# Attention phase: spreading the early query and key loads over the first steps, and sharing the fill of the constant key rows between two engines

A Trainium2 kernel in raw Bass, reviewed for correctness before it was run.

## The reference

~~~python
import numpy as np
import jax
import jax.numpy as jnp
def _softmax(x, axis=-1):
    return jax.nn.softmax(x, axis=axis)
def _gelu(x):
    return jax.nn.gelu(x, approximate=True)
def _silu(x):
    return jax.nn.silu(x)
def _sigmoid(x):
    return jax.nn.sigmoid(x)
def _layernorm(x, axis=-1, eps=1e-05):
    m = jnp.mean(x, axis=axis, keepdims=True)
    v = jnp.var(x, axis=axis, keepdims=True)
    return (x - m) / jnp.sqrt(v + eps)
def _scatter_add(tgt, idx, src, axis=0):
    return tgt.at[idx].add(src)
def _segment_sum(src, seg, n):
    return jax.ops.segment_sum(src, seg, n)
kernel_name = 'mk_macaron_d1_jaxref_r8_852e16'
def setup_inputs(seed: int=0):
    np.random.seed(seed)
    _w = jnp.asarray
    def _L0_attn_setup():
        import jax, jax.numpy as jnp
        import numpy as np
        N_HEAD = 16
        key = jax.random.key(seed)
        ks = jax.random.split(key, 9)
        H = 256
        def w(k, shape, scale=0.02):
            return jax.random.normal(k, shape, dtype=jnp.float32) * scale
        return {'h': jax.random.normal(ks[0], (4, 256, H), dtype=jnp.float32), 'Wq': w(ks[1], (H, H)), 'bq': w(ks[2], (H,)), 'Wk': w(ks[3], (H, H)), 'bk': w(ks[4], (H,)), 'Wv': w(ks[5], (H, H)), 'bv': w(ks[6], (H,)), 'Wo': w(ks[7], (H, H)), 'bo': w(ks[8], (H,))}
    _L0_attn_in = _L0_attn_setup()
    def _L0_ffn_setup():
        import jax, jax.numpy as jnp
        import numpy as np
        BLOCK_SIZE = 32
        HIDDEN_SIZE = 256
        MLP_DIM = 2048
        NVFP4_LUT = jnp.array([0.0, 0.5, 1.0, 1.5, 2.0, 3.0, 4.0, 6.0, 0.0, -0.5, -1.0, -1.5, -2.0, -3.0, -4.0, -6.0], dtype=jnp.float32)
        def dequant_nvfp4(W_packed, scales, block=BLOCK_SIZE):
            N = W_packed.shape[0]
            low = W_packed & 15
            high = W_packed >> 4 & 15
            idx = jnp.stack([low, high], axis=-1).reshape(N, -1)
            vals = NVFP4_LUT[idx]
            K = vals.shape[1]
            vals = vals.reshape(N, K // block, block) * scales[:, :, None]
            return vals.reshape(N, K)
        key = jax.random.key(seed)
        ks = jax.random.split(key, 7)
        x = jax.random.normal(ks[0], (4, 32, HIDDEN_SIZE), dtype=jnp.float32)
        gate_W_packed = jax.random.randint(ks[1], (MLP_DIM, HIDDEN_SIZE // 2), 0, 32, dtype=jnp.int32)
        gate_scales = jax.random.uniform(ks[2], (MLP_DIM, HIDDEN_SIZE // BLOCK_SIZE), dtype=jnp.float32) * 0.1 + 0.001
        up_W_packed = jax.random.randint(ks[3], (MLP_DIM, HIDDEN_SIZE // 2), 0, 32, dtype=jnp.int32)
        up_scales = jax.random.uniform(ks[4], (MLP_DIM, HIDDEN_SIZE // BLOCK_SIZE), dtype=jnp.float32) * 0.1 + 0.001
        down_W_packed = jax.random.randint(ks[5], (HIDDEN_SIZE, MLP_DIM // 2), 0, 32, dtype=jnp.int32)
        down_scales = jax.random.uniform(ks[6], (HIDDEN_SIZE, MLP_DIM // BLOCK_SIZE), dtype=jnp.float32) * 0.1 + 0.001
        return {'x': x, 'gate_W_packed': gate_W_packed, 'gate_scales': gate_scales, 'up_W_packed': up_W_packed, 'up_scales': up_scales, 'down_W_packed': down_W_packed, 'down_scales': down_scales}
    _L0_ffn_in = _L0_ffn_setup()
    _d = {'L0_attn_h': _L0_attn_in['h'], 'L0_attn_Wq': _L0_attn_in['Wq'], 'L0_attn_bq': _L0_attn_in['bq'], 'L0_attn_Wk': _L0_attn_in['Wk'], 'L0_attn_bk': _L0_attn_in['bk'], 'L0_attn_Wv': _L0_attn_in['Wv'], 'L0_attn_bv': _L0_attn_in['bv'], 'L0_attn_Wo': _L0_attn_in['Wo'], 'L0_attn_bo': _L0_attn_in['bo'], 'L0_ffn_gate_W_packed': _L0_ffn_in['gate_W_packed'], 'L0_ffn_gate_scales': _L0_ffn_in['gate_scales'], 'L0_ffn_up_W_packed': _L0_ffn_in['up_W_packed'], 'L0_ffn_up_scales': _L0_ffn_in['up_scales'], 'L0_ffn_down_W_packed': _L0_ffn_in['down_W_packed'], 'L0_ffn_down_scales': _L0_ffn_in['down_scales']}
    _x0 = _d['L0_attn_h']
    _d['L0_attn_h'] = jax.random.normal(jax.random.fold_in(jax.random.key(seed), 1), (1, 2048, 256), dtype=_x0.dtype)
    del _x0
    return _d
def reference(L0_attn_h, L0_attn_Wq, L0_attn_bq, L0_attn_Wk, L0_attn_bk, L0_attn_Wv, L0_attn_bv, L0_attn_Wo, L0_attn_bo, L0_ffn_gate_W_packed, L0_ffn_gate_scales, L0_ffn_up_W_packed, L0_ffn_up_scales, L0_ffn_down_W_packed, L0_ffn_down_scales):
    def _L0_attn_ref(h, Wq, bq, Wk, bk, Wv, bv, Wo, bo):
        import jax, jax.numpy as jnp
        import numpy as np
        N_HEAD = 16
        B, S, H = h.shape
        nh = N_HEAD
        hd = H // nh
        q = (h @ Wq.T + bq).reshape(B, S, nh, hd)
        k = (h @ Wk.T + bk).reshape(B, S, nh, hd)
        v = (h @ Wv.T + bv).reshape(B, S, nh, hd)
        scale = 1.0 / jnp.sqrt(jnp.float32(hd))
        scores = jnp.einsum('bqhd,bkhd->bhqk', q, k) * scale
        causal = jnp.tril(jnp.ones((S, S), dtype=bool))
        scores = jnp.where(causal, scores, jnp.finfo(scores.dtype).min)
        attn = jax.nn.softmax(scores, axis=-1)
        o = jnp.einsum('bhqk,bkhd->bqhd', attn, v).reshape(B, S, H)
        return o @ Wo.T + bo
    def _L0_ffn_ref(x, gate_W_packed, gate_scales, up_W_packed, up_scales, down_W_packed, down_scales):
        import jax, jax.numpy as jnp
        import numpy as np
        BLOCK_SIZE = 32
        HIDDEN_SIZE = 256
        MLP_DIM = 2048
        NVFP4_LUT = jnp.array([0.0, 0.5, 1.0, 1.5, 2.0, 3.0, 4.0, 6.0, 0.0, -0.5, -1.0, -1.5, -2.0, -3.0, -4.0, -6.0], dtype=jnp.float32)
        def dequant_nvfp4(W_packed, scales, block=BLOCK_SIZE):
            N = W_packed.shape[0]
            low = W_packed & 15
            high = W_packed >> 4 & 15
            idx = jnp.stack([low, high], axis=-1).reshape(N, -1)
            vals = NVFP4_LUT[idx]
            K = vals.shape[1]
            vals = vals.reshape(N, K // block, block) * scales[:, :, None]
            return vals.reshape(N, K)
        B, S, H = x.shape
        xt = x.reshape(B * S, H)
        Wg = dequant_nvfp4(gate_W_packed, gate_scales)
        Wu = dequant_nvfp4(up_W_packed, up_scales)
        Wd = dequant_nvfp4(down_W_packed, down_scales)
        gate = jnp.einsum('th,nh->tn', xt, Wg)
        up = jnp.einsum('th,nh->tn', xt, Wu)
        gelu = jnp.tanh(0.7978845608028654 * (gate + 0.044715 * gate ** 3)) * gate * 0.5 + gate * 0.5
        inter = gelu * up
        out = jnp.einsum('tn,hn->th', inter, Wd)
        return out.reshape(B, S, H)
    x = L0_attn_h
    x = x + 0.5 * _L0_ffn_ref(_layernorm(x, axis=-1), L0_ffn_gate_W_packed, L0_ffn_gate_scales, L0_ffn_up_W_packed, L0_ffn_up_scales, L0_ffn_down_W_packed, L0_ffn_down_scales)
    x = x + _L0_attn_ref(_layernorm(x, axis=-1), L0_attn_Wq, L0_attn_bq, L0_attn_Wk, L0_attn_bk, L0_attn_Wv, L0_attn_bv, L0_attn_Wo, L0_attn_bo)
    x = x + 0.5 * _L0_ffn_ref(_layernorm(x, axis=-1), L0_ffn_gate_W_packed, L0_ffn_gate_scales, L0_ffn_up_W_packed, L0_ffn_up_scales, L0_ffn_down_W_packed, L0_ffn_down_scales)
    return x
_drawn_inputs = setup_inputs
def setup_inputs(seed=0):
    import zlib
    import numpy as np
    out = dict(_drawn_inputs(seed))
    spreads = {}
    factors = {'L0_attn_Wq': 8.0,
     'L0_attn_bq': 8.0,
     'L0_attn_Wk': 8.0,
     'L0_attn_bk': 64.0,
     'L0_attn_Wv': 8.0,
     'L0_attn_bv': 8.0,
     'L0_attn_Wo': 8.0,
     'L0_attn_bo': 23.12}
    for name, (base, spread) in spreads.items():
        noise = np.random.default_rng([zlib.crc32(name.encode()), seed]).standard_normal(out[name].shape)
        drawn = base * np.exp(spread * noise) if base else spread * noise
        out[name] = jnp.asarray(drawn.astype(out[name].dtype))
    for name, factor in factors.items():
        out[name] = (out[name] * factor).astype(out[name].dtype)
    return out
~~~

## The kernel before

This version passed the check below.

Parts that the change does not touch are left out, as marked.

~~~python
from contextlib import ExitStack
import concourse.bass as bass
from concourse import mybir
F32 = mybir.dt.float32
F32R = mybir.dt.float32r
BF16 = mybir.dt.bfloat16
I32 = mybir.dt.int32
U8 = mybir.dt.uint8
U16 = mybir.dt.uint16
F16 = mybir.dt.float16
ALU = mybir.AluOpType
ACT = mybir.ActivationFunctionType
AX = mybir.AxisListType
P = 128
T, H, F = 2048, 256, 2048
NH = 16
HD = H // NH
EPS = 1e-5
TT = T // P
BT = 512
NB = T // BT
SUB = BT // P
PL = 2
NQ = F // P
GT = 4
NG = NQ // GT
BLK = 16
PASSES = ((0, 0), (0, 1), (1, 0))
MASKED = -1e30
CREDIT = 2
START = -3e38
NPAIR = NH // 2
HALF = 64
NPART = 3
Q_PARTS = (0, 0, 0, 1, 1, 2)
K_PARTS = (0, 1, 2, 0, 1, 0)
NKB = T // P
KR = len(Q_PARTS) * HD
QSLOTS = 4
KSLOTS = 12
LOADS = 13
SBANKS = 3
MBANKS = 3
PRING = 8
VW = 34
def build_program(nc, h, Wq, bq, Wk, bk, Wv, bv, Wo, bo, gW, gS, uW, uS, dW, dS, out):
    nc.disable_value_cache = True
    outer = ExitStack()
    def tensors(stack, phase):
        return lambda name, shape, dt: stack.enter_context(nc.sbuf_tensor(f"{phase}_{name}", shape, dt))
    with outer:
# ... lines 52 to 63 left out
        psum = outer.enter_context(nc.psum_tensor("psum", [P, 8, BT], F32))
        qk_dram = nc.dram_tensor("qk_parts", (2 * NPART, H, T), BF16, kind="Internal").ap()
        v_dram = nc.dram_tensor("v_rows", (NPAIR, P, NKB, 2 * HD), F32, kind="Internal").ap()
        def as_f32(ap):
            return ap.bitcast(F32)
        def norm_stats(b):
            for i in range(SUB):
                t = b * SUB + i
                last = nc.vector.bn_stats(stats[:, bass.ds(t, 1), :].rearrange("p o c -> p (o c)"),
                                          x[:, bass.ds(t, 1), :].rearrange("p o c -> p (o c)"))
            return last
        def norm_vector(dve, s):
            for t in range(TT):
# ... lines 77 to 94 left out
        def turn_tensor(xb, bank):
            for pl in range(PL):
                for i in range(SUB):
                    last = nc.tensor.transpose(psum[:, bank + pl, i * P:(i + 1) * P],
                                               xb[:, i, pl::PL], ident[:, :])
            return last
        def dequantise(s):
            with ExitStack() as st:
# ... lines 103 to 113 left out
                NGR = 3 * NG
                def rows(w):
                    return w.rearrange("(c p two) j -> p c two j", p=P, two=2)
                with nc.Block() as block:
                    @block.sync
                    def _(sp):
# ... lines 120 to 134 left out
                        sp.wait_ge(s["x"], 16 * (TT // 4))
                    @block.gpsimd
                    def _(pool):
                        nc.gpsimd.memset(ident[:, :], 0.0).then_inc(s["ident"], 1)
                        pool.wait_ge(s["ident"], 1)
                        nc.gpsimd.affine_select(out=ident[:, :], in_=ident[:, :], compare_op=ALU.not_equal, fill=1.0,
                                                base=0, pattern=[[-1, P]], channel_multiplier=1).then_inc(s["ident"], 1)
                        pool.wait_ge(s["ident"], 2)
                        nc.gpsimd.tensor_copy(identb[:, :], ident[:, :]).then_inc(s["ident"], 1)
                    @block.scalar
                    def _(act):
                        def widen(n):
                            g, m = divmod(n, 3)
                            if n >= 2:
                                act.wait_ge(s["turned_s"], n - 1)
                            src = (scales[:, m, g, :, :] if m < 2 else
                                   d_scales[:, :, 16 * g:16 * (g + 1)].rearrange("p hh (c b) -> p c hh b", c=2))
                            to = wide[:, n % 2, :, :].rearrange("p i (a b) -> p i a b", b=BLK)
                            if m < 2:
                                nc.scalar.activation(to, src.unsqueeze(3).broadcast_to([P, GT, P // BLK, BLK]),
                                                     ACT.Copy).then_inc(s["wide"], 2)
                            else:
                                for c in range(2):
                                    nc.scalar.activation(to[:, 2 * c:2 * c + 2], src[:, c].unsqueeze(3).broadcast_to([P, 2, P // BLK, BLK]),
                                                         ACT.Copy).then_inc(s["wide"], 1)
                        for n in range(NGR + 1):
                            if n < NGR:
                                act.wait_ge(s[f"codes{n}"], 16 if n % 3 < 2 else 32)
                                if n >= 2:
                                    act.wait_ge(s["turned_c"], n - 1)
# ... lines 165 to 224 left out
        def ffn(phase, s, store):
            with ExitStack() as st:
# ... lines 227 to 231 left out
                ACC = 6
                SPLIT = NQ // 2
# ... lines 234 to 237 left out
                with nc.Block() as block:
                    @block.tensor
                    def _(pe):
# ... lines 241 to 257 left out
                        def down(b, q):
# ... lines 259 to 262 left out
                            for i in range(SUB):
                                for n, (a, e) in enumerate(PASSES):
                                    last = nc.tensor.matmul(psum[:, ACC + i // 2, (i % 2) * H:(i % 2 + 1) * H],
                                                            inner[:, a, q % 2, i * P:(i + 1) * P],
                                                            w_part[e][:, 3 * (c // 2) + 2, pl, (c % 2) * H:(c % 2 + 1) * H],
                                                            start=(q == 0 and n == 0 and i % 2 == 0),
                                                            stop=(q == NQ - 1 and n == 2), skip_group_check=True)
                            last.then_inc(s["down"], 1)
                        def block_steps(b, k, following):
# ... lines 272 to 315 left out
                    def _(dve):
# ... lines 317 to 337 left out
                        def block_steps(b, k, following):
                            for q in range(NQ):
                                n = b * NQ + q
                                u = q % 2
                                if q == 2 and k == 1:
                                    add(b - 1)
                                if q == 4 and k == 1 and not store:
                                    norm_stats(b - 1)
                                if q >= 1:
# ... lines 347 to 363 left out
                        loop(nc.vector, block_steps)
                    @block.gpsimd
                    def _(pool):
                        pool.sem_inc(s["down"], CREDIT)
                        pool.sem_inc(s["turned"], 1)
                    @block.sync
                    def _(sp):
# ... lines 371 to 376 left out
        def qkv(s):
            with ExitStack() as st:
# ... lines 379 to 386 left out
                NU = 4
# ... lines 388 to 392 left out
                SCALE = HD ** -0.5
# ... lines 394 to 397 left out
                with nc.Block() as block:
# ... lines 399 to 464 left out
                    def _(act):
# ... lines 466 to 468 left out
                        def part(b, u, j):
                            n = b * NU + u
                            if j == 0:
                                act.wait_ge(s["full"], n + 1 + NU)
                                act.wait_ge(s[f"part_out{u}"], (b + 1) * 16)
                            else:
                                act.wait_ge(s["rest"], n + 1)
                            nc.scalar.activation(parts[:, u, j, :], (full if j == 0 else rest)[:, u, :],
                                                 ACT.Copy).then_inc(s[f"part_{j + 1}"], 1)
                        def block_steps(b, k, following):
                            for u in range(NU):
# ... lines 480 to 482 left out
                                nc.scalar.activation(full[:, u, :], psum[:, u, :], ACT.Identity,
                                                     scale=SCALE if kind == 0 else 1.0,
                                                     bias=bias_q[:, half:half + 1] if kind == 0 else bias[:, 1, half:half + 1]
                                                     ).then_inc(s["full"], 1)
                                part(b, u, 0)
# ... lines 488 to 503 left out
                    def _(dve):
# ... lines 505 to 508 left out
                        def lesser(b, u, j):
                            n = b * NU + u
                            dve.wait_ge(s[f"part_{j + 1}"], n + 1)
                            if j == 0:
                                nc.vector.tensor_tensor(rest[:, u, :], full[:, u, :], parts[:, u, 0, :], ALU.subtract).then_inc(s["rest"], 1)
                            else:
                                nc.vector.tensor_tensor(parts[:, u, 2, :], rest[:, u, :], parts[:, u, 1, :], ALU.subtract).then_inc(s["part_3"], 1)
                        def block_steps(b, k, following):
# ... lines 517 to 532 left out
                        split(0, 0)
                        for m in range(3):
                            dve.wait_ge(s["wfull"], m + 1)
                            nc.vector.tensor_copy(wt[:, 0, m, :, :], wfull[:, m, :, :]).then_inc(s["wt_hi"], 1)
                            dve.wait_ge(s["wt_hi"], m + 1)
                            nc.vector.tensor_tensor(wt[:, 1, m, :, :], wfull[:, m, :, :], as_f32(wt[:, 0, m, :, :]),
                                                    ALU.subtract).then_inc(s["wt_lo"], 1)
                        loop(nc.vector, block_steps)
                    @block.gpsimd
                    def _(pool):
                        pool.sem_inc(s["turned"], 1)
                        for u in range(NU):
                            pool.sem_inc(s[f"part_out{u}"], 16)
                            pool.sem_inc(s[f"v_out{u}"], 16)
        def attention(s):
            groups = [(qt, p) for half in range(2) for p in range(NPAIR) for qt in (2 * half, 2 * half + 1)]
            NG_A = len(groups)
            steps = [(g, kb) for g, (qt, _) in enumerate(groups) for kb in range(0, SUB * (qt + 1), 2)]
            NS = len(steps)
            begin = [next(d for d, e in enumerate(steps) if e[0] == g) for g in range(NG_A)] + [NS]
            NL = NG_A // 2
            def places():
                first, before, owner, at = [], [], [None] * KSLOTS, 0
                for n in range(NL):
                    size = groups[2 * n + 1][0] + 1
                    if at + size > KSLOTS:
                        at = 0
                    first.append(at)
                    old = [owner[k] for k in range(at, at + size)] + [n - QSLOTS]
                    before.append(max(o for o in old if o is not None))
                    for k in range(at, at + size):
                        owner[k] = n
                    at += size
                return first, before
            slot, before = places()
            def free_at(n):
                return begin[2 * before[n] + 2] + 1 if before[n] >= 0 else -1
            chunks = [(g, i, c) for g, (qt, _) in enumerate(groups) for i in range(SUB) for c in range(qt + 1)]
            LEAD = 4
            def chunk_steps():
                room = [3 if d < 8 or 34 <= d < 48 else 2 for d in range(NS)]
                at, d = [], NS - 1
                for g, _, _ in reversed(chunks):
                    loaded = free_at(g // 2) + 6 if before[g // 2] >= 0 else -1
                    d = min(d, begin[g] - 1 - LEAD)
                    while d > loaded and not room[d]:
                        d -= 1
                    d = max(d, loaded)
                    if d >= 0:
                        room[d] -= 1
                    at.append(max(d, -1))
                return at[::-1]
            chunk_at = chunk_steps()
            ends = [max(e for e, c in enumerate(chunks) if c[0] == g) for g in range(NG_A)]
            turn_at = [-1] + [chunk_at[ends[g]] + 2 if chunk_at[ends[g]] >= 0 else 0 for g in range(1, NG_A)]
            def turned(d):
                return [g for g in range(NG_A) if turn_at[g] == d]
            def maxima_behind(d, j):
                mine = [(e, hd) for e, a in enumerate(chunk_at) if a == d for hd in range(2)]
                return mine[len(mine) * CUTS[j] // 10:len(mine) * CUTS[j + 1] // 10]
            CUTS = (0, 3, 5, 8, 10)
            def ended(d):
                return steps[d][0] if d == NS - 1 or steps[d + 1][0] != steps[d][0] else None
            def gathered(d):
                return ended(d - 2) if 2 <= d < NS else None
            def x_numbers():
                n, turns, gathers = 0, {}, {}
                for d in range(-1, NS):
                    if gathered(d) is not None:
                        gathers[gathered(d)] = n
                        n += 1
                    for g in turned(d):
                        turns[g] = n
                        n += 1
                gathers[NG_A - 1] = n
                return turns, gathers
            turn_use, gather_use = x_numbers()
            S0, M0, O0, X0 = 0, 3, 6, 7
            def first_query(qt, kb):
                at = max(0, P * (kb - SUB * qt))
                return 0 if (qt, kb) == (0, 1) else at
            masks = [(d, j) for d, (g, kb) in enumerate(steps) if kb >= SUB * groups[g][0] for j in range(4)]
            with ExitStack() as st:
                tb = tensors(st, "attn")
                q_st = tb("q_st", [P, 2, QSLOTS, 2 * BT], BF16)
                k_st = tb("k_st", [P, 2, KSLOTS, BT], BF16)
                prob = tb("prob", [P, PRING, BT], F32)
                vals = tb("vals", [P, KSLOTS * SUB, VW], F32)
                o_sb = tb("o_sb", [P, 2, BT], F32)
                pick = tb("pick", [P, VW], F32)
                mask = tb("mask", [P, BT], BF16)
                junk = tb("junk", [P, 2, BT], BF16)
                part_max = tb("part_max", [P, 2, 2, SUB, NB], F32)
                row_max = tb("row_max", [P, 2, 2, SUB], F32)
                max_parts = tb("max_parts", [P, 2, 2, NPART, SUB], BF16)
                max_rest = tb("max_rest", [P, 2, SUB], F32)
                max_rows = tb("max_rows", [2 * NPART * SUB, 2, P], BF16)
                rden = tb("rden", [P, SUB, 2], F32)
                spare = stats[:, :, :].rearrange("p t c -> p (t c)")
                identb = spare[:, 0:P // 2].bitcast(BF16)
                with nc.Block() as block:
                    @block.sync
                    def _(sp):
                        def load(n, j):
                            qt, p = groups[2 * n]
                            b, k0, keys = n % QSLOTS, slot[n], (qt + 2) * BT
                            hd, j = divmod(j, 6)
                            rows = slice(p * 2 * HD + hd * HD, p * 2 * HD + (hd + 1) * HD)
                            if hd == 2:
                                sp.dma_start(vals[:, k0 * SUB:(k0 + qt + 2) * SUB, 1:1 + 2 * HD], v_dram[p, :, 0:SUB * (qt + 2), :]
                                             ).then_inc(s[f"stack{b}"], 16)
                            elif j < 3:
                                j, n, part = ((0, 3, 0), (3, 2, 1), (5, 1, 2))[j]
                                sp.dma_start(q_st[j * HD:(j + n) * HD, hd, b, :], qk_dram[part, rows, qt * BT:keys].unsqueeze(0).broadcast_to(
                                                 [n, HD, 2 * BT])).then_inc(s[f"stack{b}"], 16)
                            else:
                                j, n = ((0, 3), (3, 2), (5, 1))[j - 3]
                                sp.dma_start(k_st[j * HD:(j + n) * HD, hd, k0:k0 + qt + 2, :].rearrange("p c t -> p (c t)"),
                                             qk_dram[NPART:NPART + n, rows, 0:keys]).then_inc(s[f"stack{b}"], 16)
                        def max_row(g):
                            sp.wait_ge(s["max_rows"], g + 1)
                            b, o = g // 2 % QSLOTS, g % 2 * BT
                            for hd in range(2):
                                sp.dma_start(q_st[KR:KR + NPART, hd, b, o:o + BT], max_rows[NPART * SUB * hd:NPART * SUB * (hd + 1), g % 2, :]
                                             ).then_inc(s[f"max_in{g % 4}"], 16)
                        for n in range(QSLOTS):
                            for j in range(LOADS):
                                load(n, j)
                        for d in range(-1, NS):
                            for g in turned(d):
                                max_row(g)
                            for n in range(QSLOTS, NL):
                                for j in range(LOADS):
                                    if free_at(n) + j // 3 == d:
                                        if j == 0:
                                            sp.wait_ge(s["weighted"], begin[2 * before[n] + 2])
                                        load(n, j)
                    @block.gpsimd
                    def _(pool):
                        nc.gpsimd.tensor_copy(identb[:, :], ident[:, :]).then_inc(s["made"], 1)
                        nc.gpsimd.memset(mask[:, :], 0.0).then_inc(s["made"], 1)
                        pool.wait_ge(s["made"], 2)
                        nc.gpsimd.affine_select(out=mask[:, BT - P:BT], in_=mask[:, BT - P:BT], compare_op=ALU.is_ge, fill=MASKED,
                                                base=0, pattern=[[-1, P]], channel_multiplier=1).then_inc(s["made"], 1)
                        pool.wait_ge(s["made"], 3)
                        nc.gpsimd.memset(pick[:, :], 0.0).then_inc(s["made"], 1)
                        n = 4
                        for hd, (first, den) in enumerate(((1, 0), (HD - 1, 2 * HD - 1))):
                            for k in range(2):
                                row = 32 * (2 * hd + k)
                                for cols, r in ((pick[:, hd * HD:(hd + 1) * HD], row + first), (pick[:, 2 * HD + hd:2 * HD + hd + 1], row + den)):
                                    pool.wait_ge(s["made"], n)
                                    nc.gpsimd.affine_select(out=cols, in_=cols, compare_op=ALU.not_equal, fill=1.0, base=-r,
                                                            pattern=[[-1, cols.shape[1]]], channel_multiplier=1).then_inc(s["made"], 1)
                                    n += 1
                        nc.gpsimd.memset(vals[:, :, 0:1], 1.0).then_inc(s["made"], 1)
                        nc.gpsimd.memset(vals[:, :, VW - 1:VW], 1.0).then_inc(s["made"], 1)
                        def split_max(g):
                            pool.wait_ge(s["row_max"], g + 1)
                            if g >= 2:
                                pool.wait_ge(s["x_full"], turn_use[g - 2] + 1)
                            if g >= 1:
                                pool.wait_ge(s["max_parts"], g)
                            nc.gpsimd.tensor_copy(max_parts[:, g % 2, :, 0, :], row_max[:, g % 2]).then_inc(s["max_step"], 1)
                            pool.wait_ge(s["max_step"], 3 * g + 1)
                            nc.gpsimd.tensor_tensor(max_rest[:, :, :], row_max[:, g % 2], max_parts[:, g % 2, :, 0, :],
                                                    ALU.subtract).then_inc(s["max_step"], 1)
                            pool.wait_ge(s["max_step"], 3 * g + 2)
                            nc.gpsimd.tensor_copy(max_parts[:, g % 2, :, 1, :], max_rest[:, :, :]).then_inc(s["max_step"], 1)
                            pool.wait_ge(s["max_step"], 3 * g + 3)
                            nc.gpsimd.tensor_tensor(max_parts[:, g % 2, :, 2, :], max_rest[:, :, :], max_parts[:, g % 2, :, 1, :],
                                                    ALU.subtract).then_inc(s["max_parts"], 1)
                        def mask_prob(d, j):
                            g, kb = steps[d]
                            qt = groups[g][0]
                            kb += j // 2
                            at = first_query(qt, kb)
                            wide = 2 * P if (qt, kb) == (0, 1) else P
                            t = prob[:, (4 * d + j) % PRING, at:at + wide]
                            pool.wait_ge(s["exp"], 4 * d + j + 1)
                            nc.gpsimd.affine_select(out=t, in_=t, compare_op=ALU.is_ge, fill=0.0, base=P - wide,
                                                    pattern=[[1, wide]], channel_multiplier=-1).then_inc(s["masked"], 1)
                        for d in range(-1, NS):
                            for g in range(NG_A):
                                if chunk_at[ends[g]] == d:
                                    split_max(g)
                            for j in range(4):
                                if (d, j) in masks:
                                    mask_prob(d, j)
                    @block.tensor
                    def _(pe):
                        def score(d, j):
                            g, kb = steps[d]
                            qt, b, k0 = groups[g][0], g // 2 % QSLOTS, slot[g // 2]
                            k, hd = divmod(j, 2)
                            at = first_query(qt, kb + k)
                            n = 4 * d + j
                            if kb == 0 and j == 0:
                                pe.wait_ge(s[f"max_in{g % 4}"], 32 * (g // 4 + 1))
                            if n >= SBANKS:
                                pe.wait_ge(s["exp"], n - SBANKS + 1)
                            rows = slice(0, KR + NPART)
                            c, o = divmod(kb + k, SUB)
                            nc.tensor.matmul(psum[:, S0 + n % SBANKS, at:BT], k_st[rows, hd, k0 + c, o * P:(o + 1) * P],
                                             q_st[rows, hd, b, g % 2 * BT + at:g % 2 * BT + BT], start=True, stop=True).then_inc(s["scored"], 1)
                        def maxima(e, hd):
                            g, i, c = chunks[e]
                            qt, b, k0 = groups[g][0], g // 2 % QSLOTS, slot[g // 2]
                            if i == 0 and c == 0 and hd == 0:
                                pe.wait_ge(s[f"stack{b}"], LOADS * 16 * (g // 2 // QSLOTS + 1))
                            n = 2 * e + hd
                            if n >= MBANKS:
                                pe.wait_ge(s["max_read"], n - MBANKS + 1)
                            cols = BT if c < qt else P * (i + 1)
                            nc.tensor.matmul(psum[:, M0 + n % MBANKS, 0:cols], q_st[0:KR, hd, b, g % 2 * BT + i * P:g % 2 * BT + (i + 1) * P],
                                             k_st[0:KR, hd, k0 + c, 0:cols], start=True, stop=True).then_inc(s["max_scored"], 1)
                        def turn_max(g):
                            pe.wait_ge(s["max_parts"], g + 1)
                            if turn_use[g]:
                                pe.wait_ge(s["x_free"], turn_use[g])
                            nc.tensor.transpose(psum[0:2 * NPART * SUB, X0, 0:HALF].bitcast(BF16),
                                                max_parts[:, g % 2].rearrange("p a b c -> p (a b c)"), identb[:, :]
                                                ).then_inc(s["x_full"], 1)
                        def weigh(d):
                            g, kb = steps[d]
                            qt, k0 = groups[g][0], slot[g // 2]
                            pe.wait_ge(s["exp"], 4 * d + 4)
                            done = sum(1 for e, _ in masks if e <= d)
                            if kb >= SUB * qt:
                                pe.wait_ge(s["masked"], done)
                            if kb == 0 and g:
                                pe.wait_ge(s["o_copied"], g)
                            for hd in range(2):
                                for k in range(2):
                                    at = first_query(qt, kb + k)
                                    r = 32 * (2 * hd + k)
# ... lines 769 to 773 left out
                        def gather(g):
# ... lines 775 to 779 left out
                            last.then_inc(s["x_full"], 1)
                        pe.wait_ge(s["ones"], 1)
                        for e, a in enumerate(chunk_at):
                            if a < 0:
                                for hd in range(2):
                                    maxima(e, hd)
                            if e == ends[0] + 3:
                                pe.wait_ge(s["made"], 14)
                                turn_max(0)
                        for d in range(NS):
                            for j in range(4):
                                score(d, j)
                                for e, hd in maxima_behind(d, j):
                                    maxima(e, hd)
                                if j == 2 and gathered(d) is not None:
                                    gather(gathered(d))
                            for g in turned(d):
# ... lines 797 to 802 left out
                    def _(act):
                        def copy_out(g):
                            act.wait_ge(s["weighted"], begin[g + 1])
                            if g >= 2:
                                act.wait_ge(s["x_full"], gather_use[g - 2] + 1)
# ... lines 808 to 817 left out
                        for d, (g, kb) in enumerate(steps):
# ... lines 819 to 826 left out
                            for t in turned(d):
                                copy_max(t)
                            if d >= 1 and ended(d - 1) is not None:
                                copy_out(ended(d - 1))
                        copy_out(NG_A - 1)
                    @block.vector
                    def _(dve):
                        def maxima(e, hd):
                            g, i, c = chunks[e]
                            qt = groups[g][0]
                            n = 2 * e + hd
                            bank = M0 + n % MBANKS
                            to = part_max[:, g % 2, hd, i, c:c + 1]
                            if i == 0 and c == 0 and hd == 0 and g >= 2:
                                dve.wait_ge(s["row_max"], g - 1)
                            if c == qt and any(b[2] == groups[b[0]][0] for b in chunks[:e]):
                                before_it = max(f for f in range(e) if chunks[f][2] == groups[chunks[f][0]][0])
                                dve.wait_ge(s["max_read"], 2 * before_it + hd + 1)
                            dve.wait_ge(s["max_scored"], n + 1)
                            if c < qt:
                                nc.vector.tensor_reduce(to, psum[:, bank, :], AX.X, ALU.max).then_inc(s["max_read"], 1)
                            else:
                                cols = P * (i + 1)
                                nc.vector.tensor_tensor_reduce(out=junk[:, hd, 0:cols], in0=psum[:, bank, 0:cols],
                                                               in1=mask[:, BT - cols:BT], scale=1.0, scalar=START,
                                                               op0=ALU.add, op1=ALU.max, accum_out=to).then_inc(s["max_read"], 1)
                            if e == ends[g] and hd == 1:
                                dve.wait_ge(s["max_read"], n + 1)
                                if g >= 2:
                                    dve.wait_ge(s["max_parts"], g - 1)
                                nc.vector.tensor_reduce(row_max[:, g % 2], part_max[:, g % 2, :, :, 0:qt + 1], AX.X, ALU.max
                                                        ).then_inc(s["row_max"], 1)
                        def normalise(g):
                            qt, p = groups[g]
                            dve.wait_ge(s["x_full"], gather_use[g] + 1)
                            if g:
                                dve.wait_ge(s["x_free"], gather_use[g - 1] + 1)
                            got = psum[:, X0, 0:SUB * VW].rearrange("p (i c) -> p i c", c=VW)
                            nc.vector.reciprocal(rden[:, :, :], got[:, :, 2 * HD:]).then_inc(s["rden"], 1)
                            dve.wait_ge(s["rden"], g + 1)
                            nc.vector.tensor_tensor(heads[:, qt * SUB:(qt + 1) * SUB, p * 2 * HD:(p + 1) * 2 * HD].rearrange(
                                                        "p i (a c) -> p i a c", c=HD),
                                                    got[:, :, 0:2 * HD].rearrange("p i (a c) -> p i a c", c=HD),
                                                    rden[:, :, :].unsqueeze(3).broadcast_to([P, SUB, 2, HD]),
                                                    ALU.mult).then_inc(s["x_free"], 1)
                        nc.vector.memset(k_st[KR:P, :, :, :], -1.0).then_inc(s["ones"], 1)
                        dve.wait_ge(s["made"], 3)
                        for e, a in enumerate(chunk_at):
                            if a < 0:
                                for hd in range(2):
                                    maxima(e, hd)
                        for d in range(NS):
                            for j in range(4):
                                for e, hd in maxima_behind(d, j):
                                    maxima(e, hd)
                                if j == 2 and gathered(d) is not None:
                                    normalise(gathered(d))
                        normalise(NG_A - 1)
        def project(s):
            with ExitStack() as st:
                tb = tensors(st, "proj")
                raw = tb("raw_o", [P, 2, H], F32)
                wfull = tb("wfull_o", [P, PL, H], F32)
                wt = tb("wt_o", [P, 2, PL, H], F32R)
                bias = tb("bias_o", [P, H], F32)
                xb = tb("xb", [P, SUB, H], F32)
                ot = tb("ot", [P, 2, 2, PL, BT], F32R)
                def loop(engine, block_steps):
                    with engine.Fori(0, NB // 2) as it:
                        block_steps(it * 2, 0, it * 2 + 1)
                        block_steps(it * 2 + 1, 1, it * -2 + 2)
                with nc.Block() as block:
                    @block.sync
                    def _(sp):
                        sp.dma_start(raw[:, :, :], Wo.rearrange("(hh p) c -> p hh c", p=P)).then_inc(s["loaded"], 16)
                        sp.dma_start(bias[:, :], bo.rearrange("(o c) -> o c", o=1).broadcast_to([P, H])).then_inc(s["loaded"], 16)
                    @block.gpsimd
                    def _(pool):
                        pool.wait_ge(s["loaded"], 32)
                        for b in range(NB):
                            tiles = x[:, b * SUB:(b + 1) * SUB, :]
                            nc.gpsimd.tensor_tensor(tiles, tiles, bias[:, :].unsqueeze(1).broadcast_to([P, SUB, H]),
                                                    ALU.add).then_inc(s["biased"], 1)
                    @block.tensor
# ... lines 911 to 977 left out
        NORM = "aggr var std rstd xb "
        W_SEMS = "scales x ident turned_s wide turned_c byte turned weight w_hi w_lo step value " + " ".join(f"codes{n}" for n in range(3 * NG))
        F_SEMS = NORM + "turned gu product inner_lo down added xt_hi xt_lo gelu inner_hi stored"
        Q_SEMS = NORM + ("loaded wt wfull wt_hi wt_lo turned xt_hi xt_lo full unit v_sum v bias_q part_1 part_2 part_3 rest "
                         "part_out0 part_out1 part_out2 part_out3 v_out0 v_out1 v_out2 v_out3")
        A_SEMS = ("stack0 stack1 stack2 stack3 max_in0 max_in1 max_in2 max_in3 made ones scored exp masked weighted "
                  "o_copied max_scored max_read x_full x_free row_max max_step max_parts max_rows rden")
        O_SEMS = "xb loaded wt wfull wt_hi wt_lo turned ot_hi ot_lo summed added biased"
        def named(phase, names):
            return {n: outer.enter_context(nc.semaphore(f"{phase}_{n}")) for n in names.split()}
# ... lines 988 to 993 left out
_INS = ["L0_attn_h", "L0_attn_Wq", "L0_attn_bq", "L0_attn_Wk", "L0_attn_bk", "L0_attn_Wv", "L0_attn_bv", "L0_attn_Wo",
        "L0_attn_bo", "L0_ffn_gate_W_packed", "L0_ffn_gate_scales", "L0_ffn_up_W_packed", "L0_ffn_up_scales",
        "L0_ffn_down_W_packed", "L0_ffn_down_scales"]
def kernel(**inputs):
# ... lines 998 to 1003 left out
    for name in _INS:
        a = _np.ascontiguousarray(inputs[name])
        arrays[f"in_{name}"] = a
        args.append(nc.dram_tensor(f"in_{name}", a.shape, _mybir.dt.from_np(a.dtype), kind="ExternalInput").ap())
    args.append(nc.dram_tensor("out", (1, T, H), F32, kind="ExternalOutput").ap())
    build_program(nc, *args)
    r = _run(nc, [arrays], core_ids=[0])
    return r.results[0]["out"]
~~~

## The change

The attention phase used to issue the loads of all four initial slots before any max-row transfer, and VectorE filled the whole constant block of `k_st` before its first reduction. The new version loads only pairs 0 and 1 up front. Pairs 2 and 3 are issued three DMAs per step from steps 1 and 6, so the first max rows do not queue behind them. VectorE fills only key slots 0 to 3, which the first four groups use. GpSimd fills slots 4 to 11, and TensorE waits for that part before group 4.

~~~diff
--- before.py
+++ after.py
@@ -565,9 +565,9 @@
                     at += size
                 return first, before
             slot, before = places()
             def free_at(n):
-                return begin[2 * before[n] + 2] + 1 if before[n] >= 0 else -1
+                return begin[2 * before[n] + 2] + 1 if before[n] >= 0 else (-1, -1, 1, 6)[n]
             chunks = [(g, i, c) for g, (qt, _) in enumerate(groups) for i in range(SUB) for c in range(qt + 1)]
             LEAD = 4
             def chunk_steps():
                 room = [3 if d < 8 or 34 <= d < 48 else 2 for d in range(NS)]
@@ -654,18 +654,18 @@
                             b, o = g // 2 % QSLOTS, g % 2 * BT
                             for hd in range(2):
                                 sp.dma_start(q_st[KR:KR + NPART, hd, b, o:o + BT], max_rows[NPART * SUB * hd:NPART * SUB * (hd + 1), g % 2, :]
                                              ).then_inc(s[f"max_in{g % 4}"], 16)
-                        for n in range(QSLOTS):
+                        for n in range(2):
                             for j in range(LOADS):
                                 load(n, j)
                         for d in range(-1, NS):
                             for g in turned(d):
                                 max_row(g)
-                            for n in range(QSLOTS, NL):
+                            for n in range(2, NL):
                                 for j in range(LOADS):
                                     if free_at(n) + j // 3 == d:
-                                        if j == 0:
+                                        if j == 0 and before[n] >= 0:
                                             sp.wait_ge(s["weighted"], begin[2 * before[n] + 2])
                                         load(n, j)
                     @block.gpsimd
                     def _(pool):
@@ -686,8 +686,10 @@
                                                             pattern=[[-1, cols.shape[1]]], channel_multiplier=1).then_inc(s["made"], 1)
                                     n += 1
                         nc.gpsimd.memset(vals[:, :, 0:1], 1.0).then_inc(s["made"], 1)
                         nc.gpsimd.memset(vals[:, :, VW - 1:VW], 1.0).then_inc(s["made"], 1)
+                        pool.wait_ge(s["made"], 14)
+                        nc.gpsimd.memset(k_st[KR:P, :, 4:KSLOTS, :], -1.0).then_inc(s["ones"], 1)
                         def split_max(g):
                             pool.wait_ge(s["row_max"], g + 1)
                             if g >= 2:
                                 pool.wait_ge(s["x_full"], turn_use[g - 2] + 1)
@@ -728,8 +730,10 @@
                             at = first_query(qt, kb + k)
                             n = 4 * d + j
                             if kb == 0 and j == 0:
                                 pe.wait_ge(s[f"max_in{g % 4}"], 32 * (g // 4 + 1))
+                                if g == 4:
+                                    pe.wait_ge(s["ones"], 2)
                             if n >= SBANKS:
                                 pe.wait_ge(s["exp"], n - SBANKS + 1)
                             rows = slice(0, KR + NPART)
                             c, o = divmod(kb + k, SUB)
@@ -868,9 +872,9 @@
                                                         "p i (a c) -> p i a c", c=HD),
                                                     got[:, :, 0:2 * HD].rearrange("p i (a c) -> p i a c", c=HD),
                                                     rden[:, :, :].unsqueeze(3).broadcast_to([P, SUB, 2, HD]),
                                                     ALU.mult).then_inc(s["x_free"], 1)
-                        nc.vector.memset(k_st[KR:P, :, :, :], -1.0).then_inc(s["ones"], 1)
+                        nc.vector.memset(k_st[KR:P, :, 0:4, :], -1.0).then_inc(s["ones"], 1)
                         dve.wait_ge(s["made"], 3)
                         for e, a in enumerate(chunk_at):
                             if a < 0:
                                 for hd in range(2):
~~~

## The check

The check is the build for the chip, then a run in the instruction-level simulator with its race detector on. The run must end, and the outputs must be finite and agree with the reference within bounds. The ways it can end:

A. it passes
B. a data race: two accesses to the same memory (SBUF, PSUM or DRAM) that nothing orders, a PSUM bank conflict among them
C. a semaphore race: a wait that different increments can meet, or an increment or clear that is not ordered with a wait and can change what the wait sees
D. deadlock or hang: instructions wait on each other for ever, whether the build finds the cycle, the simulator stops, or the run times out
E. NaN or inf turns up in an output or on the way
F. wrong values: finite, but they differ from the reference by more than the check allows
G. a read of memory that was never written or still holds another tile's data, or an access out of bounds
H. the build refuses the kernel: no space, an operand or instruction that the hardware rules do not allow, or a check of the builder such as low-precision accumulation
I. the chip stops the program with an error

## The review, before the run

**Order of the loads against the max rows (least trusted).** SP has one program order. In each step `d` it first runs `max_row(g)` for `turned(d)`, which blocks on `sp.wait_ge(s["max_rows"], g + 1)`, and only then issues that step's loads. This has to be compared with TensorE's order.

- Group starts are `begin` = 0, 2, 6, 8, 12, 14, 18, 20, and so on.
- `before[0..3]` = -4..-1, so `chunk_steps` uses `loaded = -1` for pairs 0 to 3. The new `free_at` values never reach the chunk schedule.
- Packing backwards, with room 3 below step 8 and 2 above:
  - g=7 takes 15..12 and g=6 takes 11..10.
  - g=5 has its deadline at 9 and takes 2, 2, 3, 1 chunks at 9, 8, 7, 6.
  - g=4 takes two at 6 and two at 5.
  - g=3 has its deadline at 3 and takes 3, 3, 2 at 3, 2, 1.
  - g=2 takes one at 1 and three at 0.
- So the first chunk of pair 2 (g=4, i=0, c=0) is at step 5. `turn_at[3]` = 3 + 2 = 5 as well.

Pair 2 has `free_at` 1, so its 13 loads go out at d = 1..5. The last one, j=12, goes out at d=5, after `max_row(3)` in the same step.

On TensorE, step 5 runs the four `score`/`maxima` rounds before `for g in turned(d)`. `maxima_behind(5, 0)` holds one of four entries, and that entry is g=4's first chunk. It waits for `stack2 >= LOADS * 16 = 208`. Only 12 loads, 192, can have arrived.

The thirteenth load is behind `max_rows >= 4`. That needs ScalarE's copy of the transpose made by `turn_max(3)`, which TensorE issues only at the end of step 5. TensorE waits for SP, and SP waits for TensorE through ScalarE. The cycle does not depend on timing.

Before the change all of `stack2` was issued before the first `max_row`. Pairs from 4 on are safe because their chunks start no earlier than `free_at + 6`.

**Pair 3.** Loads go out at d = 6..10 and the first chunk is at 10. `turned(8)` is g=4 and `turned(11)` is g=5, with none at 9 or 10, so pair 3 alone closes no cycle. Pair 4's wait for `weighted >= 6` at d=7 is also met before step 10.

**Semaphore `ones`.** VectorE's memset of slots 0..3 and GpSimd's memset of slots 4..11 both add 1, and nothing orders them. TensorE's opening `pe.wait_ge(s["ones"], 1)` could be met by either. The GpSimd increment comes after 14 small operations and a larger memset, so VectorE should be first in the run. It is still an ambiguous wait, and a strict detector may report it before the hang. The wait for 2 at g=4 is sound because it needs both.

**`k_st` regions.** `KR` = 6*16 = 96. Loads write partitions 0..95 and the memsets write 96..127, so they are disjoint. Groups 0..3 use slots 0..3. Pair 2 begins at slot 4, matching the split. `maxima` reads only rows 0 to `KR`, so it needs no constants.

**`made`.** The count is 3 + 1 + 8 + 2 = 14, so `pool.wait_ge(s["made"], 14)` is met.

**Load coverage.** Pairs 0 and 1 are issued up front. Pairs 2 to 15 each match five consecutive steps exactly once. Skipping the `weighted` wait for `before < 0` is right, since those slots have no earlier owner.

**Operands.** A bf16 memset of -1.0 on partitions 96..127 in SBUF has the same form as before. GpSimd touches no PSUM here.

**Numerics.** Values and formulas do not change.

Chances: A 4%, B 3%, C 34%, D 55%, E 1%, F 1%, G 1%, H 1%, I 0%.
Forecast: D.

## The result

The version failed with a semaphore race.

~~~text
SemaphoreRace: PE (I-7151) waits for semaphore $180 attn_ones >= 1, which can be met by DVE (I-12647) (incremented it to 1) and also by Pool (I-6318) (incremented it to 2): on hardware the wait may pass after either.
~~~

## The repair

A later version passed the same check. Against the failing version:

~~~diff
--- before.py
+++ after.py
@@ -560,26 +560,26 @@
                     first.append(at)
                     old = [owner[k] for k in range(at, at + size)] + [n - QSLOTS]
                     before.append(max(o for o in old if o is not None))
                     for k in range(at, at + size):
                         owner[k] = n
                     at += size
                 return first, before
             slot, before = places()
             def free_at(n):
-                return begin[2 * before[n] + 2] + 1 if before[n] >= 0 else (-1, -1, 1, 6)[n]
+                return begin[2 * before[n] + 2] + 1 if before[n] >= 0 else (-1, -1, 0, 3)[n]
             chunks = [(g, i, c) for g, (qt, _) in enumerate(groups) for i in range(SUB) for c in range(qt + 1)]
             LEAD = 4
             def chunk_steps():
                 room = [3 if d < 8 or 34 <= d < 48 else 2 for d in range(NS)]
                 at, d = [], NS - 1
                 for g, _, _ in reversed(chunks):
-                    loaded = free_at(g // 2) + 6 if before[g // 2] >= 0 else -1
+                    loaded = free_at(g // 2) + 6 if g >= 4 else -1
                     d = min(d, begin[g] - 1 - LEAD)
                     while d > loaded and not room[d]:
                         d -= 1
                     d = max(d, loaded)
                     if d >= 0:
                         room[d] -= 1
                     at.append(max(d, -1))
                 return at[::-1]
             chunk_at = chunk_steps()
@@ -681,20 +681,18 @@
                             for k in range(2):
                                 row = 32 * (2 * hd + k)
                                 for cols, r in ((pick[:, hd * HD:(hd + 1) * HD], row + first), (pick[:, 2 * HD + hd:2 * HD + hd + 1], row + den)):
                                     pool.wait_ge(s["made"], n)
                                     nc.gpsimd.affine_select(out=cols, in_=cols, compare_op=ALU.not_equal, fill=1.0, base=-r,
                                                             pattern=[[-1, cols.shape[1]]], channel_multiplier=1).then_inc(s["made"], 1)
                                     n += 1
                         nc.gpsimd.memset(vals[:, :, 0:1], 1.0).then_inc(s["made"], 1)
                         nc.gpsimd.memset(vals[:, :, VW - 1:VW], 1.0).then_inc(s["made"], 1)
-                        pool.wait_ge(s["made"], 14)
-                        nc.gpsimd.memset(k_st[KR:P, :, 4:KSLOTS, :], -1.0).then_inc(s["ones"], 1)
                         def split_max(g):
                             pool.wait_ge(s["row_max"], g + 1)
                             if g >= 2:
                                 pool.wait_ge(s["x_full"], turn_use[g - 2] + 1)
                             if g >= 1:
                                 pool.wait_ge(s["max_parts"], g)
                             nc.gpsimd.tensor_copy(max_parts[:, g % 2, :, 0, :], row_max[:, g % 2]).then_inc(s["max_step"], 1)
                             pool.wait_ge(s["max_step"], 3 * g + 1)
                             nc.gpsimd.tensor_tensor(max_rest[:, :, :], row_max[:, g % 2], max_parts[:, g % 2, :, 0, :],
@@ -725,20 +723,20 @@
                     def _(pe):
                         def score(d, j):
                             g, kb = steps[d]
                             qt, b, k0 = groups[g][0], g // 2 % QSLOTS, slot[g // 2]
                             k, hd = divmod(j, 2)
                             at = first_query(qt, kb + k)
                             n = 4 * d + j
                             if kb == 0 and j == 0:
                                 pe.wait_ge(s[f"max_in{g % 4}"], 32 * (g // 4 + 1))
-                                if g == 4:
-                                    pe.wait_ge(s["ones"], 2)
+                                if g == 2:
+                                    pe.wait_ge(s["late_ones"], 1)
                             if n >= SBANKS:
                                 pe.wait_ge(s["exp"], n - SBANKS + 1)
                             rows = slice(0, KR + NPART)
                             c, o = divmod(kb + k, SUB)
                             nc.tensor.matmul(psum[:, S0 + n % SBANKS, at:BT], k_st[rows, hd, k0 + c, o * P:(o + 1) * P],
                                              q_st[rows, hd, b, g % 2 * BT + at:g % 2 * BT + BT], start=True, stop=True).then_inc(s["scored"], 1)
                         def maxima(e, hd):
                             g, i, c = chunks[e]
                             qt, b, k0 = groups[g][0], g // 2 % QSLOTS, slot[g // 2]
@@ -867,24 +865,25 @@
                                 dve.wait_ge(s["x_free"], gather_use[g - 1] + 1)
                             got = psum[:, X0, 0:SUB * VW].rearrange("p (i c) -> p i c", c=VW)
                             nc.vector.reciprocal(rden[:, :, :], got[:, :, 2 * HD:]).then_inc(s["rden"], 1)
                             dve.wait_ge(s["rden"], g + 1)
                             nc.vector.tensor_tensor(heads[:, qt * SUB:(qt + 1) * SUB, p * 2 * HD:(p + 1) * 2 * HD].rearrange(
                                                         "p i (a c) -> p i a c", c=HD),
                                                     got[:, :, 0:2 * HD].rearrange("p i (a c) -> p i a c", c=HD),
                                                     rden[:, :, :].unsqueeze(3).broadcast_to([P, SUB, 2, HD]),
                                                     ALU.mult).then_inc(s["x_free"], 1)
-                        nc.vector.memset(k_st[KR:P, :, 0:4, :], -1.0).then_inc(s["ones"], 1)
+                        nc.vector.memset(k_st[KR:P, :, 0:2, :], -1.0).then_inc(s["ones"], 1)
                         dve.wait_ge(s["made"], 3)
                         for e, a in enumerate(chunk_at):
                             if a < 0:
                                 for hd in range(2):
                                     maxima(e, hd)
+                        nc.vector.memset(k_st[KR:P, :, 2:KSLOTS, :], -1.0).then_inc(s["late_ones"], 1)
                         for d in range(NS):
                             for j in range(4):
                                 for e, hd in maxima_behind(d, j):
                                     maxima(e, hd)
                                 if j == 2 and gathered(d) is not None:
                                     normalise(gathered(d))
                         normalise(NG_A - 1)
         def project(s):
             with ExitStack() as st:
@@ -978,19 +977,19 @@
                         nc.vector.tensor_copy(wt[:, 0, :, :], wfull[:, :, :]).then_inc(s["wt_hi"], 1)
                         dve.wait_ge(s["wt_hi"], 1)
                         nc.vector.tensor_tensor(wt[:, 1, :, :], wfull[:, :, :], as_f32(wt[:, 0, :, :]), ALU.subtract).then_inc(s["wt_lo"], 1)
                         loop(nc.vector, block_steps)
         NORM = "aggr var std rstd xb "
         W_SEMS = "scales x ident turned_s wide turned_c byte turned weight w_hi w_lo step value " + " ".join(f"codes{n}" for n in range(3 * NG))
         F_SEMS = NORM + "turned gu product inner_lo down added xt_hi xt_lo gelu inner_hi stored"
         Q_SEMS = NORM + ("loaded wt wfull wt_hi wt_lo turned xt_hi xt_lo full unit v_sum v bias_q part_1 part_2 part_3 rest "
                          "part_out0 part_out1 part_out2 part_out3 v_out0 v_out1 v_out2 v_out3")
-        A_SEMS = ("stack0 stack1 stack2 stack3 max_in0 max_in1 max_in2 max_in3 made ones scored exp masked weighted "
+        A_SEMS = ("stack0 stack1 stack2 stack3 max_in0 max_in1 max_in2 max_in3 made ones late_ones scored exp masked weighted "
                   "o_copied max_scored max_read x_full x_free row_max max_step max_parts max_rows rden")
         O_SEMS = "xb loaded wt wfull wt_hi wt_lo turned ot_hi ot_lo summed added biased"
         def named(phase, names):
             return {n: outer.enter_context(nc.semaphore(f"{phase}_{n}")) for n in names.split()}
         dequantise(named("dequant", W_SEMS))
         ffn("ffn1", named("ffn1", F_SEMS), False)
         qkv(named("qkv", Q_SEMS))
         attention(named("attn", A_SEMS))
         project(named("proj", O_SEMS))
~~~

## Which parts matter

Each of these was run through the same check:

- the repair without its part at lines 569 to 569 (from `return begin[2 * before[n] + 2] + 1 if before[n] >= 0 else (-1, -1, 1,`) of the failing version: passed the check
- the repair without its part at lines 576 to 576 (from `loaded = free_at(g // 2) + 6 if before[g // 2] >= 0 else -1`) of the failing version: passed the check
- the repair without its part at lines 876 to 876 (from `nc.vector.memset(k_st[KR:P, :, 0:4, :], -1.0).then_inc(s["ones"], 1)`) of the failing version: passed the check
- only the part of the repair at lines 690 to 691 (from `pool.wait_ge(s["made"], 14)`) of the failing version: deadlocked ("DeadlockException: Deadlock detected! / simulate(): machine quiescent with 13 timeline(s) still parked — deadlock: /   core 0 I-11015: parked on SemWait { wait: SyncWait { sync_type: semaphore, id: 181, ant_name: Some("attn_scored"), wait_mode: sem_ge_imm, wait_value: Some(22), wait_reg: None }, receive_overhead_ns: 8 }")
- only the part of the repair at lines 876 to 876 (from `nc.vector.memset(k_st[KR:P, :, 0:4, :], -1.0).then_inc(s["ones"], 1)`) of the failing version: failed with a semaphore race ("SemaphoreRace: Pool (I-6318) increments semaphore 180:attn_ones from 1 to 2 and is not ordered after PE (I-7151)'s wait for it >= 1, which can be met by DVE (I-12647) (incremented it to 1) and also by this update: on hardware the wait may pass after either.")
- the repair without its part at lines 690 to 691 (from `pool.wait_ge(s["made"], 14)`) of the failing version: failed with a semaphore race ("SemaphoreRace: Pool (I-6318) increments semaphore 180:attn_ones from 1 to 2 and is not ordered after PE (I-7151)'s wait for it >= 1, which can be met by DVE (I-12647) (incremented it to 1) and also by this update: on hardware the wait may pass after either.")

## Why

**The fault.** Before the change, `ones` had one increment, on VectorE's memset of all of `k_st[KR:P, ...]`, and one wait, TensorE's opening `pe.wait_ge(s["ones"], 1)`. The change splits the memset between two engines, and both increment the same semaphore:

- VectorE: `nc.vector.memset(k_st[KR:P, :, 0:4, :], -1.0).then_inc(s["ones"], 1)`
- GpSimd: `nc.gpsimd.memset(k_st[KR:P, :, 4:KSLOTS, :], -1.0).then_inc(s["ones"], 1)`

No line orders one increment against the other, and GpSimd's is not held back until TensorE's wait has passed. A count of 1 therefore does not say which part of `k_st` is filled. In the run VectorE raised the count to 1 and GpSimd to 2. The checker still objects, because the wait "can be met by" either. The later wait for 2 at `g == 4` needs both increments, so the message does not concern it.

**What removes it.** The repair deletes the GpSimd memset with its increment. The second fill goes to VectorE, on its own semaphore: `nc.vector.memset(k_st[KR:P, :, 2:KSLOTS, :], -1.0).then_inc(s["late_ones"], 1)`. TensorE waits for it at `g == 2`, the first group whose keys start at slot 2. Each semaphore then has one increment and one meaning, so this cures the ambiguity. The repair without the deletion still reports the race.

**A second fault behind the first.** The deletion alone deadlocks, with an engine parked on `attn_scored` at 22. `score(d, j)` raises `scored` to 4d + j + 1, so `score(5, 1)` would supply 22. Between `score(5, 0)` and `score(5, 1)` TensorE runs `maxima_behind(5, 0)`, which by the printed schedule holds the first chunk of g=4.

In code order:

- SP at d=5 runs `max_row(3)` first, then issues the thirteenth load of pair 2, since `free_at` 1 plus 12 // 3 is 5.
- TensorE at d=5 runs the `maxima` for g=4, which waits for 13 * 16 = 208 on `stack2`, and only afterwards the block `for g in turned(d)`, which serves g=3.

TensorE therefore waits for SP's thirteenth load. SP waits for `max_rows` of g=3, which follows TensorE's later transpose. The bodies of that block and of `copy_max` are left out, so this last link is inferred.

That trial also keeps the wait for `ones` at 2 with one increment left. It would block only at g=4's first score, n = 48, long after 22.

Two lines of the repair address the hang, and each suffices beside the rest:

- `(-1, -1, 0, 3)[n]` issues pair 2's last load at d=4.
- `if g >= 4` in `loaded` moves the chunks of g=4 and later to `free_at + 6` or after.

The repair passes without either one. The repair without both of them was not run.

**What does not matter.** Narrowing VectorE's first memset from `0:4` to `0:2` is not needed: the repair passes without it, with slots 2 and 3 written twice by one engine. Alone it leaves the race.

**Not settled.** No run shows the failing version's race cured with the GpSimd memset kept on a semaphore of its own (not run). By the printed schedule, the step-5 hang would then remain. The repair without its `late_ones` wait or its second memset was not run either.

## On a chip

The early wait looks harmless on a chip: until the scores, TensorE's `maxima` read `q_st[0:KR, ...]` and `k_st[0:KR, ...]`, `turn_max(0)` reads `max_parts` and `identb`, none of them the constant rows, and the first score waits for `max_in0`, which follows VectorE reductions issued after its memset (partly through lines left out). So here the checker mainly objects to an ambiguous wait. The hang at step 5 follows from program order and would stop a chip too. This rests on the code and on the deadlock of the trial; nothing was run on a chip.

## The review in hindsight

The review named the cause and chose another letter. It wrote that "TensorE's opening `pe.wait_ge(s["ones"], 1)` could be met by either", then gave D 55% and C 34%. That "VectorE should be first in the run" was right. What fell short is "a strict detector may report it before the hang", which left the order of the two failures open. Arrival order in one run does not settle a semaphore race, and the message reports one although VectorE did come first.

The order of the two failures could be read from the code. GpSimd's increment stands before `split_max(0)` in its program. That feeds `turn_max(0)`, then the max row, then `max_in0`, for which `score(0, 0)` waits. So, taking the link through the left-out `copy_max` as inferred, the ambiguous increment happens before the first score, and the hang is at step 5.

The deadlock analysis was sound. Its count of 192 against 208, and its place between `score(5, 0)` and `score(5, 1)`, fit the trial that parked on `attn_scored` at 22. It was the second failure, not the first.

## What to carry to other kernels

When one producer of a semaphore is split over two engines, look at every wait below the full total: if either increment can meet it, the checker reports a race even when the run takes the intended order. Consider giving each part its own semaphore, with a wait before that part is first read; the repair did this and also kept the parts on one engine.

When loads are moved later into an engine's program, compare the step of the last load with the step of its first consumer, including waits that stand ahead of the load in the same step. When two faults are found, trace which one the run must reach first.
